# Closing windows: layer-norm statistics, Newton step and normalisation re-spread over the four chunks of a window on Scalar and Vector

A Trainium2 kernel in raw Bass, reviewed for correctness before it was run.

## The reference

~~~python
import numpy as np
import jax
import jax.numpy as jnp
def _softmax(x, axis=-1):
    return jax.nn.softmax(x, axis=axis)
def _gelu(x):
    return jax.nn.gelu(x, approximate=True)
def _silu(x):
    return jax.nn.silu(x)
def _sigmoid(x):
    return jax.nn.sigmoid(x)
def _layernorm(x, axis=-1, eps=1e-05):
    m = jnp.mean(x, axis=axis, keepdims=True)
    v = jnp.var(x, axis=axis, keepdims=True)
    return (x - m) / jnp.sqrt(v + eps)
def _scatter_add(tgt, idx, src, axis=0):
    return tgt.at[idx].add(src)
def _segment_sum(src, seg, n):
    return jax.ops.segment_sum(src, seg, n)
kernel_name = 'mk_adj_resnorm_d1_adj_r2_3fdbcf'
def setup_inputs(seed: int=0):
    np.random.seed(seed)
    _w = jnp.asarray
    def _rec_inputs():
        import jax
        import jax.numpy as jnp
        _gk = jax.random.key(seed)
        x = -0.000929 + 1 * jax.random.normal(jax.random.fold_in(_gk, 1), (8192, 128), jnp.float32)
        _a = jax.random.bernoulli(jax.random.fold_in(_gk, 2), 0.000976562, (8192, 8192))
        _a = jnp.logical_or(_a, jnp.eye(8192, dtype=bool))
        _af = _a.astype(jnp.float32)
        _af = _af * jax.random.uniform(jax.random.fold_in(_gk, 3), (8192, 8192), jnp.float32, 0.05, 1)
        adj = _af
        return (x, adj)
    x, adj = _rec_inputs()
    def _L0_gnn_setup():
        import jax, jax.numpy as jnp
        import numpy as np
        N = 4096
        D = 128
        key = jax.random.key(seed)
        kx, ka, kw1, kw2 = jax.random.split(key, 4)
        x = jax.random.normal(kx, (N, D), dtype=jnp.float32)
        A = jax.random.uniform(ka, (N, N), dtype=jnp.float32)
        s = 0.05
        W1 = jax.random.normal(kw1, (D, D), dtype=jnp.float32) * s
        b1 = jnp.zeros((D,), dtype=jnp.float32)
        W2 = jax.random.normal(kw2, (D, D), dtype=jnp.float32) * s
        b2 = jnp.zeros((D,), dtype=jnp.float32)
        return {'x': x, 'A': A, 'W1': W1, 'b1': b1, 'W2': W2, 'b2': b2}
    _L0_gnn_all = _L0_gnn_setup()
    _L0_gnn_in = {k: v for k, v in _L0_gnn_all.items() if k in ('W1', 'b1', 'W2', 'b2')}
    del _L0_gnn_all
    return {'x': x, 'adj': adj, 'L0_gnn_W1': _L0_gnn_in['W1'], 'L0_gnn_b1': _L0_gnn_in['b1'], 'L0_gnn_W2': _L0_gnn_in['W2'], 'L0_gnn_b2': _L0_gnn_in['b2']}
def reference(x, adj, L0_gnn_W1, L0_gnn_b1, L0_gnn_W2, L0_gnn_b2):
    import jax
    import jax.numpy as jnp
    def _L0_gnn_ref(x, A, W1, b1, W2, b2):
        import jax, jax.numpy as jnp
        import numpy as np
        N = 4096
        D = 128
        h = jax.nn.relu(jnp.matmul(A, jnp.matmul(x, W1)) + b1)
        h = jax.nn.relu(jnp.matmul(A, jnp.matmul(h, W2)) + b2)
        return h
    x = _layernorm(x + _L0_gnn_ref(x, adj, L0_gnn_W1, L0_gnn_b1, L0_gnn_W2, L0_gnn_b2), axis=-1)
    return x
_drawn_inputs = setup_inputs
def setup_inputs(seed=0):
    import zlib
    import numpy as np
    out = dict(_drawn_inputs(seed))
    spreads = {'L0_gnn_b1': (0.0, 0.1), 'L0_gnn_b2': (0.0, 0.1)}
    factors = {}
    for name, (base, spread) in spreads.items():
        noise = np.random.default_rng([zlib.crc32(name.encode()), seed]).standard_normal(out[name].shape)
        drawn = base * np.exp(spread * noise) if base else spread * noise
        out[name] = jnp.asarray(drawn.astype(out[name].dtype))
    for name, factor in factors.items():
        out[name] = (out[name] * factor).astype(out[name].dtype)
    return out
~~~

## The kernel before

This version passed the check below.

~~~python
from contextlib import ExitStack
import concourse.bass as bass
from concourse import mybir
ALU = mybir.AluOpType
ACT = mybir.ActivationFunctionType
F32 = mybir.dt.float32
F32R = mybir.dt.float32r
P = 128
D = 128
BLOCK = 512
TILES = BLOCK // P
HALF = 2
CHUNKS = TILES // HALF
RING = 4
GROUP = 2
LAGS = 6
ALIGN = 32
EARLY = 4
EPS = 1e-5
LAYER1, FUSED, AGAIN = "layer1", "fused", "again"
def row_plan(phase, blocks):
    known = GROUP * phase
    own, ahead = list(range(known, known + GROUP)), list(range(known + GROUP, blocks))
    single = [(LAYER1, None, kb) for kb in (ahead[:-1] + own + ahead[-1:] if phase else own + ahead)]
    again = [(AGAIN, q, kb) for q in range(phase) for kb in range(known - GROUP, known)]
    fused = [(FUSED, None, kb) for kb in range(known)]
    begin = single[:-2][:2]
    light = begin + again + single[len(begin):-2]
    paired = len(light) - (EARLY if GROUP * (phase + 1) == blocks else 0)
    plan, used = [], 0
    for n, block in enumerate(light):
        plan.append(block)
        while used < min(len(fused), len(fused) * (n + 1) // paired):
            plan.append(fused[used])
            used += 1
    return plan + single[-2:]
def kept_column(j, c, blocks):
    return blocks - 2 * HALF * (c + 1) + j * HALF
def columns_kept(phase, blocks):
    return sum(GROUP * (phase + 1) <= kept_column(0, c, blocks) for c in range(GROUP))
class Row:
    def __init__(self, phase, blocks):
        self.phase, self.start = phase, GROUP * phase
        self.chunks = [(kind, q, kb, half) for kind, q, kb in row_plan(phase, blocks) for half in range(CHUNKS)]
        self.first, self.last = {}, {}
        for n, (kind, q, _, _) in enumerate(self.chunks):
            sums = {LAYER1: ["one"], FUSED: ["one", "two"], AGAIN: [q]}[kind]
            for s in sums:
                self.first.setdefault(s, n)
                self.last[s] = n
        self.leaving = sorted((s for s in self.last if s != "one"), key=lambda s: self.last[s])
        assert all(self.last[s] + RING < len(self.chunks) for s in self.leaving)
        assert len(self.chunks) % RING == 0
        self.last_of_column = {kb: n for n, (kind, _, kb, _) in enumerate(self.chunks) if kind == FUSED}
        self.keeps = {n: kb - self.start for n, (kind, _, kb, _) in enumerate(self.chunks)
                      if kind == LAYER1 and kb - self.start < columns_kept(phase, blocks)}
        self.rereads = {n: kb - self.start + GROUP for n, (kind, q, kb, _) in enumerate(self.chunks)
                        if kind == AGAIN and q == phase - 1
                        and kb - self.start + GROUP < columns_kept(phase - 1, blocks)}
        loaded = [n for n in range(len(self.chunks)) if n not in self.rereads]
        self.loads = [sum(m % RING == s for m in loaded) for s in range(RING)]
        self.loads_before = {n: sum(m % RING == n % RING for m in loaded if m < n) for n in loaded}
        self.load_after = {}
        for n in loaded:
            after = [m for m in loaded if m < n and m % RING == n % RING] or [n - RING]
            if n in self.keeps:
                after += [m for m, c in self.rereads.items() if c == self.keeps[n]
                          and self.chunks[m][3] == self.chunks[n][3]]
                assert max(after) < n
            self.load_after[n] = max(after)
    def leaving_before(self, n):
        return [s for s in self.leaving if self.last[s] + RING == n]
    def row_of(self, q, r):
        return r + (GROUP * q - self.start)
def gnn_kernel(nc, a_t, x_t, w1, b1, w2, b2, ident, out):
    blocks = x_t.shape[1] // BLOCK
    phases = blocks // GROUP
    rows = [Row(p, blocks) for p in range(phases)]
    per_row = [len(r.chunks) for r in rows]
    in_dram = blocks * CHUNKS
    begins = [GROUP * sum(per_row[:p]) for p in range(phases + 1)]
    leaves = [GROUP * sum(len(r.leaving) for r in rows[:p]) for p in range(phases + 1)]
    loads_begin = [[GROUP * sum(r.loads[s] for r in rows[:p]) for s in range(RING)] for p in range(phases + 1)]
    early = range(2 * GROUP, blocks - GROUP, 2)
    closing = [(kb, half) for kb in range(blocks - GROUP, blocks) for half in range(CHUNKS)]
    assert len(closing) == RING and blocks % 2 == 0 and GROUP == HALF == 2 and BLOCK == HALF * CHUNKS * P
    with ExitStack() as ctx:
        def sb(name, shape, dt=F32):
            return ctx.enter_context(nc.sbuf_tensor(name, shape, dt))
        def psum(name, shape):
            return ctx.enter_context(nc.psum_tensor(name, shape, F32))
        def sem(name):
            return ctx.enter_context(nc.semaphore(name))
        base_of_y = -(-nc.sbuf_base // ALIGN) * ALIGN
        y_hi = sb("y_hi", [P, blocks, BLOCK], F32R)
        y_lo = sb("y_lo", [P, blocks, BLOCK], F32R)
        z_hi = sb("z_hi", [P, blocks, BLOCK], F32R)
        z_lo = sb("z_lo", [P, blocks, BLOCK], F32R)
        size = blocks * BLOCK * mybir.dt.size(F32)
        y_place = [nc.alloc_sbuf_tensor_at(f"y_place{h}", [P, blocks, BLOCK], F32, offset=base_of_y + h * size)
                   for h in range(CHUNKS)]
        z_place = [nc.alloc_sbuf_tensor_at(f"z_place{h}", [P, blocks, BLOCK], F32, offset=base_of_y + (2 + h) * size)
                   for h in range(CHUNKS)]
        a_raw = sb("a_raw", [P, RING, HALF, BLOCK])
        a_hi = sb("a_hi", [P, RING, HALF, BLOCK], F32R)
        a_lo = sb("a_lo", [P, RING, HALF, BLOCK], F32R)
        side = sb("side", [P, blocks, BLOCK])
        row_t = sb("row_t", [P, 2, BLOCK])
        x_again = sb("x_again", [P, 2, BLOCK])
        result = sb("result", [P, 2, BLOCK])
        w1_sb = sb("w1_sb", [P, D])
        w2_sb = sb("w2_sb", [P, D])
        id_sb = sb("id_sb", [P, P])
        bias = sb("bias", [P, 2])
        stats = sb("stats", [P, TILES, 6])
        mean_var = sb("mean_var", [P, TILES, 2])
        eps = sb("eps", [P, 1])
        deviation = sb("deviation", [P, TILES])
        guess = sb("guess", [P, TILES])
        newton = sb("newton", [P, TILES])
        inverse = sb("inverse", [P, TILES])
        shift = sb("shift", [P, TILES])
        one = psum("one", [P, 2, BLOCK])
        two = psum("two", [P, BLOCK])
        again = psum("again", [P, 2, BLOCK])
        small = psum("small", [P, 2, BLOCK])
        w1_in, weights_in, eps_set = sem("w1_in"), sem("weights_in"), sem("eps_set")
        x_in = [sem(f"x_in{g}") for g in range(blocks)]
        a_in = [sem(f"a_in{s}") for s in range(RING)]
        early_in = sem("early_in")
        kept_waits = sem("kept_waits")
        a_hi_made = sem("a_hi_made")
        a_lo_made = sem("a_lo_made")
        a_used = sem("a_used")
        y_summed, y_hi_made, y_lo_made = sem("y_summed"), sem("y_hi_made"), sem("y_lo_made")
        h1_made = sem("h1_made")
        z_summed, z_hi_made, z_lo_made = sem("z_summed"), sem("z_hi_made"), sem("z_lo_made")
        two_left = sem("two_left")
        h2_summed, h2_made = sem("h2_summed"), sem("h2_made")
        x_again_in = [sem(f"x_again_in{s}") for s in range(2)]
        residual_made, turned, measured = sem("residual_made"), sem("turned"), sem("measured")
        variance_made, rooted, inverted = sem("variance_made"), sem("rooted"), sem("inverted")
        shift_made, result_made = sem("shift_made"), sem("result_made")
        stored = [sem(f"stored{s}") for s in range(2)]
        def turns(eng, turn):
            for p, row in enumerate(rows):
                if p in (0, phases - 1):
                    for j in range(GROUP):
                        turn(row, j * per_row[p] + begins[p], j + row.start, p > 0 or j > 0)
                    continue
                with eng.Fori(0, GROUP) as j:
                    turn(row, j * per_row[p] + begins[p], j + row.start, True)
        def windows(eng, window):
            def at(w):
                window(w, w % 2, lambda lag: 0 <= w - lag < blocks)
            for w in range(LAGS):
                at(w)
            with eng.Fori(LAGS // 2, blocks // 2 - 1) as i:
                for parity in range(2):
                    window(i * 2 + parity, parity, lambda lag: True)
            for w in range(blocks - 2, blocks + LAGS):
                at(w)
        def closing_base(w):
            return w * len(closing) + begins[phases]
        def kept(j, c, half):
            return z_place[half][:, bass.ds(kept_column(j, c, blocks), HALF), :]
        def from_y(column, half):
            return y_place[half][:, bass.ds(column, HALF), :]
        def raw(n, row, r):
            _, _, kb, half = row.chunks[n]
            if n in row.keeps or n in row.rereads:
                return kept(r - row.start, row.keeps.get(n, row.rereads.get(n)), half)
            if row.phase == phases - 1 and r == blocks - 1 and kb >= blocks - GROUP:
                return from_y((kb - (blocks - GROUP)) * HALF, half)
            return a_raw[:, n % RING, :, :]
        def is_early(parity, w, n):
            kb = closing[n][0]
            return parity == 0 and kb == blocks - GROUP and (w in early if isinstance(w, int) else True)
        def is_last(w):
            return isinstance(w, int) and w == blocks - 1
        def windows_with(n, w, parity):
            if n >= CHUNKS:
                return w
            if isinstance(w, int):
                return w - sum(e < w for e in early)
            return (w - parity) // 2 + early[0] // 2
        def raw_closing(n, w, parity):
            kb, half = closing[n]
            if is_last(w):
                return from_y((kb - (blocks - GROUP)) * HALF, half)
            return from_y(w, half) if is_early(parity, w, n) else a_raw[:, n % RING, :, :]
        block = ctx.enter_context(nc.Block())
        @block.sync
        def _(sp):
            def load(n, place, chunk, after=None):
                if after is not None:
                    sp.wait_ge(a_lo_made, after)
                sp.dma_start(place, a_t[chunk, :, :, :]).then_inc(a_in[n % RING], 16)
            def load_x(kb):
                sp.dma_start(side[:, kb, :], x_t[:, kb * BLOCK:(kb + 1) * BLOCK]).then_inc(x_in[kb], 16)
            def turn(row, base, r, later):
                if not later:
                    sp.dma_start(w1_sb[:, :], w1).then_inc(w1_in, 16)
                    load_x(0)
                    load_x(1)
                last = row.phase == phases - 1 and r == blocks - 1
                for n, (kind, q, kb, half) in enumerate(row.chunks):
                    of = row.row_of(q, r) if kind == AGAIN else r
                    for w in early:
                        if last and n == min(row.last_of_column[w + 1] + 2 * RING, len(row.chunks) - 1):
                            sp.wait_ge(a_used, base + row.last_of_column[w + 1] + 1)
                            for h in range(CHUNKS):
                                sp.dma_start(from_y(w, h), a_t[w * in_dram + CHUNKS * (blocks - GROUP) + h, :, :, :])\
                                    .then_inc(early_in, 16)
                    if last and kind == LAYER1 and half == 0:
                        column = (kb - (blocks - GROUP)) * HALF + 1
                        sp.wait_ge(a_used, base + row.last_of_column[column] + 1)
                    if n not in row.rereads:
                        load(n, raw(n, row, r), of * in_dram + (CHUNKS * kb + half),
                             None if not later and n < RING else base + (row.load_after[n] + 1))
                    if not later and n == 0:
                        sp.dma_start(w2_sb[:, :], w2).then_inc(weights_in, 16)
                        sp.dma_start(bias[:, 0:1], b1).then_inc(weights_in, 16)
                        sp.dma_start(bias[:, 1:2], b2).then_inc(weights_in, 16)
                        sp.dma_start(id_sb[:, :], ident).then_inc(weights_in, 16)
                    if not later and half == 0 and kb + 2 < blocks:
                        load_x(kb + 2)
            turns(sp, turn)
            def window(w, parity, has):
                for n, (kb, half) in enumerate(closing):
                    if has(0) and not is_last(w) and not is_early(parity, w, n):
                        skipped = parity == 1 and n < CHUNKS and (not isinstance(w, int) or w - 1 in early)
                        load(n, a_raw[:, n % RING, :, :], w * in_dram + (CHUNKS * kb + half),
                             None if skipped else closing_base(w) + (n - RING + 1))
                    if n == 3 and has(5):
                        sp.wait_ge(result_made, w - 4)
                        sp.dma_start(out[w - 5, :, :], result[:, 1 - parity, :]).then_inc(stored[1 - parity], 16)
                    if n == 3 and has(2):
                        if has(4):
                            sp.wait_ge(residual_made, w - 3)
                        sp.dma_start(x_again[:, parity, :], x_t[:, bass.ds((w - 2) * BLOCK, BLOCK)])\
                            .then_inc(x_again_in[parity], 16)
            windows(sp, window)
            for parity in range(2):
                sp.wait_ge(stored[parity], 16 * (blocks // 2))
        @block.scalar
        def _(act):
            def round_chunk(n, base, place, loads, in_register=False, first=False):
                if loads is not None:
                    act.wait_ge(a_in[n % RING], loads)
                if not first:
                    act.wait_ge(a_used, base + (n - RING + 1))
                if in_register:
                    act.sem_inc(kept_waits, 1)
                nc.scalar.copy(a_hi[:, n % RING, :, :], place).then_inc(a_hi_made, 1)
            def round_y(kb):
                act.wait_ge(y_summed, kb + 1)
                nc.scalar.copy(y_hi[:, kb, :], small[:, kb % 2, :]).then_inc(y_hi_made, 1)
            def round_z(r):
                act.wait_ge(z_summed, r + 1)
                nc.scalar.copy(z_hi[:, bass.ds(r, 1), :], small[:, 0:1, :]).then_inc(z_hi_made, 1)
            def relu_h2(r):
                act.wait_ge(h2_summed, r + 1)
                h2_t = side[:, bass.ds(r, 1), :]
                nc.scalar.activation(h2_t, h2_t, ACT.Relu, bias=bias[:, 1:2]).then_inc(h2_made, 1)
            nc.scalar.preload_act_table(ACT.Sqrt)
            def turn(row, base, r, later):
                for n in range(len(row.chunks)):
                    if later and n == 6:
                        round_z(r - 1)
                    if not later and n < 2:
                        round_y(n)
                    if not later and n >= 5 and n % 2 == 1:
                        round_y(n // 2)
                    loads = None
                    if n not in row.rereads:
                        before = (r - row.start) * row.loads[n % RING] + loads_begin[row.phase][n % RING]
                        loads = before * 16 + 16 * (row.loads_before[n] + 1)
                    round_chunk(n, base, raw(n, row, r), loads, n in row.keeps and not isinstance(r, int),
                                not later and n < RING)
            turns(act, turn)
            def window(w, parity, has):
                for n in range(len(closing)):
                    if n == 0 and has(1) and not has(2):
                        round_z(blocks - 1)
                    if n == 1 and has(0) and has(2) or n == 0 and not has(0) and has(1):
                        relu_h2(w - 2)
                    if n == 2 and has(4):
                        act.wait_ge(shift_made, w - 3)
                        if has(6):
                            act.wait_ge(stored[parity], w * 8 - (32 + 8 * parity))
                    if n >= 2 and has(4):
                        for t in range(TILES // 2 * (n - 2), TILES // 2 * (n - 1)):
                            cols = slice(t * D, (t + 1) * D)
                            scaled = nc.scalar.activation(result[:, parity, cols], one[:, parity, cols], ACT.Identity,
                                                          scale=inverse[:, t:t + 1], bias=shift[:, t:t + 1])
                        if n == 3:
                            scaled.then_inc(result_made, 1)
                    if n == 3 and not has(0) and has(1):
                        relu_h2(w - 1)
                    if n == 3 and has(3):
                        if not has(4):
                            act.wait_ge(eps_set, 1)
                        act.wait_ge(variance_made, w - 2)
                        nc.scalar.activation(deviation[:, :], mean_var[:, :, 1], ACT.Sqrt, bias=eps[:, 0:1])\
                            .then_inc(rooted, 1)
                    if has(0):
                        if is_last(w):
                            loads = None
                        elif is_early(parity, w, n):
                            loads = None
                            if isinstance(w, int) and w == early[0]:
                                act.wait_ge(early_in, 16 * CHUNKS * len(early))
                        else:
                            loads = (windows_with(n, w, parity) + (loads_begin[phases][n] + 1)) * 16
                        round_chunk(n, closing_base(w), raw_closing(n, w, parity), loads)
            windows(act, window)
        @block.vector
        def _(dve):
            def rest_of_chunk(n, base, place):
                dve.wait_ge(a_hi_made, base + (n + 1))
                nc.vector.tensor_tensor(a_lo[:, n % RING, :, :], place, a_hi[:, n % RING, :, :],
                                        ALU.subtract).then_inc(a_lo_made, 1)
            def rest_of_y(kb):
                dve.wait_ge(y_hi_made, kb + 1)
                nc.vector.tensor_tensor(y_lo[:, kb, :], small[:, kb % 2, :], y_hi[:, kb, :],
                                        ALU.subtract).then_inc(y_lo_made, 1)
            def rest_of_z(r):
                dve.wait_ge(z_hi_made, r + 1)
                nc.vector.tensor_tensor(z_lo[:, bass.ds(r, 1), :], small[:, 0:1, :], z_hi[:, bass.ds(r, 1), :],
                                        ALU.subtract).then_inc(z_lo_made, 1)
            def make_h1(r, chunks, parity):
                dve.wait_ge(weights_in, 64)
                dve.wait_ge(a_used, chunks)
                nc.vector.tensor_scalar(row_t[:, 0, :], one[:, parity, :], bias[:, 0:1], 0.0, ALU.add, ALU.max)\
                    .then_inc(h1_made, 1)
            def take_out(s, row, base, r):
                dve.wait_ge(a_used, base + (row.last[s] + 1))
                of = r if s == "two" else row.row_of(s, r)
                total = side[:, bass.ds(of, 1), :]
                part = two[:, None, :] if s == "two" else again[:, s % 2:s % 2 + 1, :]
                if s == "two" or row.phase == 1:
                    nc.vector.tensor_copy(total, part).then_inc(two_left, 1)
                else:
                    nc.vector.tensor_tensor(total, part, total, ALU.add).then_inc(two_left, 1)
            nc.vector.memset(eps[:, :], EPS).then_inc(eps_set, 1)
            dve.wait_ge(eps_set, 1)
            nc.vector.memset(shift[:, :], 0.0).then_inc(two_left, 1)
            def turn(row, base, r, later):
                for n in range(len(row.chunks)):
                    if later and n == 3:
                        make_h1(r - 1, base, bass.ds((r - 1) % 2, 1))
                    if later and n == 6:
                        rest_of_z(r - 1)
                    if not later and n < 2:
                        rest_of_y(n)
                    if not later and n >= 5 and n % 2 == 1:
                        rest_of_y(n // 2)
                    for s in row.leaving_before(n):
                        take_out(s, row, base, r)
                    rest_of_chunk(n, base, raw(n, row, r))
            turns(dve, turn)
            def window(w, parity, has):
                for n in range(len(closing)):
                    if n == 3 and has(0) and not has(1):
                        make_h1(blocks - 1, begins[phases], slice((blocks - 1) % 2, (blocks - 1) % 2 + 1))
                    if n == 0 and has(1) and not has(2):
                        rest_of_z(blocks - 1)
                    if n == 0 and has(4):
                        dve.wait_ge(rooted, w - 3)
                        if has(5):
                            dve.wait_ge(result_made, w - 4)
                        nc.vector.reciprocal(guess[:, :], deviation[:, :]).then_inc(inverted, 1)
                        dve.wait_ge(inverted, w * 4 - 15)
                        nc.vector.scalar_tensor_tensor(out=newton[:, :], in0=mean_var[:, :, 1], scalar=EPS,
                                                       in1=guess[:, :], op0=ALU.add, op1=ALU.mult)\
                            .then_inc(inverted, 1)
                        dve.wait_ge(inverted, w * 4 - 14)
                        nc.vector.scalar_tensor_tensor(out=newton[:, :], in0=newton[:, :], scalar=-0.5,
                                                       in1=guess[:, :], op0=ALU.mult, op1=ALU.mult)\
                            .then_inc(inverted, 1)
                        dve.wait_ge(inverted, w * 4 - 13)
                        nc.vector.scalar_tensor_tensor(out=inverse[:, :], in0=newton[:, :], scalar=1.5,
                                                       in1=guess[:, :], op0=ALU.add, op1=ALU.mult)\
                            .then_inc(inverted, 1)
                        dve.wait_ge(inverted, w * 4 - 12)
                        nc.vector.scalar_tensor_tensor(out=shift[:, :], in0=mean_var[:, :, 0], scalar=-1.0,
                                                       in1=inverse[:, :], op0=ALU.mult, op1=ALU.mult)\
                            .then_inc(shift_made, 1)
                    if n == 1 and has(3):
                        dve.wait_ge(turned, w - 2)
                        for t in range(TILES):
                            last = nc.vector.bn_stats(stats[:, t, :], one[:, 1 - parity, t * D:(t + 1) * D])
                        last.then_inc(measured, 1)
                        dve.wait_ge(measured, w - 2)
                    if n == (3 if has(0) else 0) and has(1):
                        dve.wait_ge(a_used, closing_base(w))
                        total = side[:, bass.ds(w - 1, 1), :]
                        nc.vector.tensor_tensor(total, again[:, 1 - parity:2 - parity, :], total, ALU.add)\
                            .then_inc(h2_summed, 1)
                    if has(0):
                        rest_of_chunk(n, closing_base(w), raw_closing(n, w, parity))
                    if n == 1 and has(3):
                        for t in range(TILES):
                            last = nc.vector.bn_aggr(mean_var[:, t, :], stats[:, t, :])
                        last.then_inc(variance_made, 1)
            windows(dve, window)
        @block.gpsimd
        def _(pool):
            pool.wait_ge(z_summed, blocks)
            pool.wait_ge(weights_in, 64)
            def add_x(r, parity, first=False):
                if not first:
                    pool.wait_ge(turned, r - 1)
                pool.wait_ge(h2_made, r + 1)
                pool.wait_ge(x_again_in[parity], r * 8 + (16 - 8 * parity))
                nc.gpsimd.tensor_tensor(row_t[:, parity:parity + 1, :], side[:, bass.ds(r, 1), :],
                                        x_again[:, parity:parity + 1, :], ALU.add).then_inc(residual_made, 1)
            add_x(0, 0, True)
            add_x(1, 1, True)
            with pool.Fori(1, blocks // 2) as i:
                for parity in range(2):
                    add_x(i * 2 + parity, parity)
        @block.tensor
        def _(pe):
            def sum_chunk(n, base, targets, half, kb):
                slot = n % RING
                pe.wait_ge(a_lo_made, base + (n + 1))
                for t in range(HALF):
                    k = (HALF * half + t) * P
                    for total, hi, lo, begins_here, ends_here in targets:
                        nc.tensor.matmul(total, lo[:, kb, k:k + P], a_hi[:, slot, t, :],
                                         start=begins_here and t == 0, stop=False)
                        nc.tensor.matmul(total, hi[:, kb, k:k + P], a_hi[:, slot, t, :], start=False, stop=False)
                        last = nc.tensor.matmul(total, hi[:, kb, k:k + P], a_lo[:, slot, t, :], start=False,
                                                stop=ends_here and t == HALF - 1)
                last.then_inc(a_used, 1)
            def sum_y(kb):
                pe.wait_ge(x_in[kb], 16)
                for t in range(TILES):
                    last = nc.tensor.matmul(small[:, kb % 2, t * D:(t + 1) * D], side[:, kb, t * P:(t + 1) * P],
                                            w1_sb[:, :], start=True, stop=True)
                last.then_inc(y_summed, 1)
            def sum_z(r):
                pe.wait_ge(weights_in, 64)
                pe.wait_ge(h1_made, r + 1)
                for t in range(TILES):
                    last = nc.tensor.matmul(small[:, 0, t * D:(t + 1) * D], row_t[:, 0, t * P:(t + 1) * P],
                                            w2_sb[:, :], start=True, stop=True)
                last.then_inc(z_summed, 1)
            def turn(row, base, r, later):
                if not later:
                    pe.wait_ge(w1_in, 16)
                    sum_y(0)
                    sum_y(1)
                left = (r - row.start) * len(row.leaving) + (leaves[row.phase] + 1)
                parity = r % 2 if row.phase == 0 else pe.snap(r % 2)
                for n, (kind, q, kb, half) in enumerate(row.chunks):
                    targets = []
                    if kind in (LAYER1, FUSED):
                        if not later and half == 0:
                            pe.wait_ge(y_lo_made, kb + 1)
                        targets.append((one[:, bass.ds(parity, 1), :], y_hi, y_lo,
                                        n == row.first["one"], n == row.last["one"]))
                    if kind == FUSED:
                        if n == row.first["two"]:
                            pe.wait_ge(two_left, left)
                        targets.append((two[:, :], z_hi, z_lo, n == row.first["two"], n == row.last["two"]))
                    if kind == AGAIN:
                        if n == row.first[q]:
                            pe.wait_ge(two_left, left + (row.leaving.index(q - 2) + 1 if q >= 2 else 0))
                        targets.append((again[:, q % 2, :], z_hi, z_lo, n == row.first[q], n == row.last[q]))
                    if kind in (FUSED, AGAIN) and half == 0:
                        pe.wait_ge(z_lo_made, kb + 1)
                    sum_chunk(n, base, targets, half, kb)
                    if later and n == 1:
                        sum_z(r - 1)
                    if not later and half == CHUNKS - 1 and kb + 2 < blocks:
                        sum_y(kb + 2)
            turns(pe, turn)
            def window(w, parity, has):
                for n, (kb, half) in enumerate(closing):
                    if has(0):
                        if n == 0 and has(2):
                            pe.wait_ge(h2_summed, w - 1)
                        elif n == 0:
                            pe.wait_ge(two_left, leaves[phases] + 1)
                        if kb == blocks - 1 and half == 0 and not has(1):
                            pe.wait_ge(z_lo_made, blocks)
                        sum_chunk(n, closing_base(w), [(again[:, parity, :], z_hi, z_lo, n == 0, n == RING - 1)],
                                  half, kb)
                        if n == 1 and not has(1):
                            sum_z(blocks - 1)
                    if n == 3 and has(2):
                        pe.wait_ge(residual_made, w - 1)
                        if has(4):
                            pe.wait_ge(result_made, w - 3)
                        for t in range(TILES):
                            last = nc.tensor.transpose(one[:, parity, t * D:(t + 1) * D],
                                                       row_t[:, parity, t * P:(t + 1) * P], id_sb[:, :])
                        last.then_inc(turned, 1)
            windows(pe, window)
def kernel(x, adj, L0_gnn_W1, L0_gnn_b1, L0_gnn_W2, L0_gnn_b2):
    import numpy as np
    import concourse.bacc as bacc
    from concourse.bass_utils import run_bass_kernel_spmd
    n = adj.shape[0]
    blocks = n // BLOCK
    a_t = np.asarray(adj).reshape(blocks, BLOCK, blocks, CHUNKS, HALF, P).transpose(0, 2, 3, 5, 4, 1)
    arrays = {
        "a_t": np.ascontiguousarray(a_t).reshape(blocks * blocks * CHUNKS, P, HALF, BLOCK),
        "x_t": np.ascontiguousarray(np.asarray(x).T),
        "w1": np.asarray(L0_gnn_W1),
        "b1": np.asarray(L0_gnn_b1).reshape(D, 1),
        "w2": np.asarray(L0_gnn_W2),
        "b2": np.asarray(L0_gnn_b2).reshape(D, 1),
        "ident": np.eye(P, dtype=np.float32),
    }
    nc = bacc.Bacc("TRN2", target_bir_lowering=False, num_devices=1, dynamic_dma_scratch_size=2048)
    ins = [nc.dram_tensor(name, a.shape, F32, kind="ExternalInput").ap() for name, a in arrays.items()]
    out = nc.dram_tensor("out", (blocks, P, BLOCK), F32, kind="ExternalOutput").ap()
    gnn_kernel(nc, *ins, out)
    result = run_bass_kernel_spmd(nc, [arrays], core_ids=[0]).results[0]["out"]
    return np.asarray(result).reshape(blocks, P, TILES, D).transpose(0, 2, 1, 3).reshape(n, D)
~~~

## The change

The layer-norm tail of each closing window is spread out so that Scalar and Vector round and split each adjacency chunk sooner. Scalar now rounds its chunk before the layer-norm work, and normalises a block in two halves: one at the end of window w, the other after the first chunk of window w+1. Vector spreads the steps of the reciprocal square root chain over the chunks, which fills its self-waits with other work. `mean_var` gets two slots so that one block's statistics survive while the next block's are written, and the square root goes straight into `guess`, which frees `deviation`.

~~~diff
--- before.py
+++ after.py
@@ -112,11 +112,10 @@
         w2_sb = sb("w2_sb", [P, D])
         id_sb = sb("id_sb", [P, P])
         bias = sb("bias", [P, 2])
         stats = sb("stats", [P, TILES, 6])
-        mean_var = sb("mean_var", [P, TILES, 2])
+        mean_var = sb("mean_var", [P, 2, TILES, 2])
         eps = sb("eps", [P, 1])
-        deviation = sb("deviation", [P, TILES])
         guess = sb("guess", [P, TILES])
         newton = sb("newton", [P, TILES])
         inverse = sb("inverse", [P, TILES])
         shift = sb("shift", [P, TILES])
@@ -262,8 +261,14 @@
             def relu_h2(r):
                 act.wait_ge(h2_summed, r + 1)
                 h2_t = side[:, bass.ds(r, 1), :]
                 nc.scalar.activation(h2_t, h2_t, ACT.Relu, bias=bias[:, 1:2]).then_inc(h2_made, 1)
+            def normalise(parity, half):
+                for t in range(TILES // 2 * half, TILES // 2 * (half + 1)):
+                    cols = slice(t * D, (t + 1) * D)
+                    scaled = nc.scalar.activation(result[:, parity, cols], one[:, parity, cols], ACT.Identity,
+                                                  scale=inverse[:, t:t + 1], bias=shift[:, t:t + 1])
+                return scaled
             nc.scalar.preload_act_table(ACT.Sqrt)
             def turn(row, base, r, later):
                 for n in range(len(row.chunks)):
                     if later and n == 6:
@@ -284,27 +289,10 @@
                     if n == 0 and has(1) and not has(2):
                         round_z(blocks - 1)
                     if n == 1 and has(0) and has(2) or n == 0 and not has(0) and has(1):
                         relu_h2(w - 2)
-                    if n == 2 and has(4):
-                        act.wait_ge(shift_made, w - 3)
-                        if has(6):
-                            act.wait_ge(stored[parity], w * 8 - (32 + 8 * parity))
-                    if n >= 2 and has(4):
-                        for t in range(TILES // 2 * (n - 2), TILES // 2 * (n - 1)):
-                            cols = slice(t * D, (t + 1) * D)
-                            scaled = nc.scalar.activation(result[:, parity, cols], one[:, parity, cols], ACT.Identity,
-                                                          scale=inverse[:, t:t + 1], bias=shift[:, t:t + 1])
-                        if n == 3:
-                            scaled.then_inc(result_made, 1)
                     if n == 3 and not has(0) and has(1):
                         relu_h2(w - 1)
-                    if n == 3 and has(3):
-                        if not has(4):
-                            act.wait_ge(eps_set, 1)
-                        act.wait_ge(variance_made, w - 2)
-                        nc.scalar.activation(deviation[:, :], mean_var[:, :, 1], ACT.Sqrt, bias=eps[:, 0:1])\
-                            .then_inc(rooted, 1)
                     if has(0):
                         if is_last(w):
                             loads = None
                         elif is_early(parity, w, n):
@@ -313,8 +301,21 @@
                                 act.wait_ge(early_in, 16 * CHUNKS * len(early))
                         else:
                             loads = (windows_with(n, w, parity) + (loads_begin[phases][n] + 1)) * 16
                         round_chunk(n, closing_base(w), raw_closing(n, w, parity), loads)
+                    if n == 3 and has(3):
+                        if not has(4):
+                            act.wait_ge(eps_set, 1)
+                        act.wait_ge(variance_made, w - 2)
+                        nc.scalar.activation(guess[:, :], mean_var[:, 1 - parity, :, 1], ACT.Sqrt, bias=eps[:, 0:1])\
+                            .then_inc(rooted, 1)
+                    if n == 3 and has(4):
+                        act.wait_ge(shift_made, w - 3)
+                        if has(6):
+                            act.wait_ge(stored[parity], w * 8 - (32 + 8 * parity))
+                        normalise(parity, 0)
+                    if n == 0 and has(5):
+                        normalise(1 - parity, 1).then_inc(result_made, 1)
             windows(act, window)
         @block.vector
         def _(dve):
             def rest_of_chunk(n, base, place):
@@ -342,8 +343,13 @@
                 if s == "two" or row.phase == 1:
                     nc.vector.tensor_copy(total, part).then_inc(two_left, 1)
                 else:
                     nc.vector.tensor_tensor(total, part, total, ALU.add).then_inc(two_left, 1)
+            def add_sums(w, parity):
+                dve.wait_ge(a_used, closing_base(w))
+                total = side[:, bass.ds(w - 1, 1), :]
+                nc.vector.tensor_tensor(total, again[:, 1 - parity:2 - parity, :], total, ALU.add)\
+                    .then_inc(h2_summed, 1)
             nc.vector.memset(eps[:, :], EPS).then_inc(eps_set, 1)
             dve.wait_ge(eps_set, 1)
             nc.vector.memset(shift[:, :], 0.0).then_inc(two_left, 1)
             def turn(row, base, r, later):
@@ -365,46 +371,48 @@
                     if n == 3 and has(0) and not has(1):
                         make_h1(blocks - 1, begins[phases], slice((blocks - 1) % 2, (blocks - 1) % 2 + 1))
                     if n == 0 and has(1) and not has(2):
                         rest_of_z(blocks - 1)
+                    if n == (3 if has(0) else 0) and has(1):
+                        add_sums(w, parity)
                     if n == 0 and has(4):
                         dve.wait_ge(rooted, w - 3)
-                        if has(5):
-                            dve.wait_ge(result_made, w - 4)
-                        nc.vector.reciprocal(guess[:, :], deviation[:, :]).then_inc(inverted, 1)
+                        nc.vector.reciprocal(guess[:, :], guess[:, :]).then_inc(inverted, 1)
+                    if n == 1 and has(4):
                         dve.wait_ge(inverted, w * 4 - 15)
-                        nc.vector.scalar_tensor_tensor(out=newton[:, :], in0=mean_var[:, :, 1], scalar=EPS,
+                        nc.vector.scalar_tensor_tensor(out=newton[:, :], in0=mean_var[:, parity, :, 1], scalar=EPS,
                                                        in1=guess[:, :], op0=ALU.add, op1=ALU.mult)\
                             .then_inc(inverted, 1)
+                    if n == 2 and has(4):
                         dve.wait_ge(inverted, w * 4 - 14)
                         nc.vector.scalar_tensor_tensor(out=newton[:, :], in0=newton[:, :], scalar=-0.5,
                                                        in1=guess[:, :], op0=ALU.mult, op1=ALU.mult)\
                             .then_inc(inverted, 1)
+                    if n == 2 and has(3):
+                        dve.wait_ge(turned, w - 2)
+                        for t in range(TILES):
+                            last = nc.vector.bn_stats(stats[:, t, :], one[:, 1 - parity, t * D:(t + 1) * D])
+                        last.then_inc(measured, 1)
+                    if n == 2 and has(4):
+                        if has(5):
+                            dve.wait_ge(result_made, w - 4)
                         dve.wait_ge(inverted, w * 4 - 13)
                         nc.vector.scalar_tensor_tensor(out=inverse[:, :], in0=newton[:, :], scalar=1.5,
                                                        in1=guess[:, :], op0=ALU.add, op1=ALU.mult)\
                             .then_inc(inverted, 1)
+                    if n == 3 and has(3):
+                        dve.wait_ge(measured, w - 2)
+                    if n == 3 and has(4):
                         dve.wait_ge(inverted, w * 4 - 12)
-                        nc.vector.scalar_tensor_tensor(out=shift[:, :], in0=mean_var[:, :, 0], scalar=-1.0,
+                        nc.vector.scalar_tensor_tensor(out=shift[:, :], in0=mean_var[:, parity, :, 0], scalar=-1.0,
                                                        in1=inverse[:, :], op0=ALU.mult, op1=ALU.mult)\
                             .then_inc(shift_made, 1)
-                    if n == 1 and has(3):
-                        dve.wait_ge(turned, w - 2)
+                    if n == 3 and has(3):
                         for t in range(TILES):
-                            last = nc.vector.bn_stats(stats[:, t, :], one[:, 1 - parity, t * D:(t + 1) * D])
-                        last.then_inc(measured, 1)
-                        dve.wait_ge(measured, w - 2)
-                    if n == (3 if has(0) else 0) and has(1):
-                        dve.wait_ge(a_used, closing_base(w))
-                        total = side[:, bass.ds(w - 1, 1), :]
-                        nc.vector.tensor_tensor(total, again[:, 1 - parity:2 - parity, :], total, ALU.add)\
-                            .then_inc(h2_summed, 1)
+                            last = nc.vector.bn_aggr(mean_var[:, 1 - parity, t, :], stats[:, t, :])
+                        last.then_inc(variance_made, 1)
                     if has(0):
                         rest_of_chunk(n, closing_base(w), raw_closing(n, w, parity))
-                    if n == 1 and has(3):
-                        for t in range(TILES):
-                            last = nc.vector.bn_aggr(mean_var[:, t, :], stats[:, t, :])
-                        last.then_inc(variance_made, 1)
             windows(dve, window)
         @block.gpsimd
         def _(pool):
             pool.wait_ge(z_summed, blocks)
~~~

## The check

The check is the build for the chip, then a run in the instruction-level simulator with its race detector on. The run must end, and the outputs must be finite and agree with the reference within bounds. The ways it can end:

A. it passes
B. a data race: two accesses to the same memory (SBUF, PSUM or DRAM) that nothing orders, a PSUM bank conflict among them
C. a semaphore race: a wait that different increments can meet, or an increment or clear that is not ordered with a wait and can change what the wait sees
D. deadlock or hang: instructions wait on each other for ever, whether the build finds the cycle, the simulator stops, or the run times out
E. NaN or inf turns up in an output or on the way
F. wrong values: finite, but they differ from the reference by more than the check allows
G. a read of memory that was never written or still holds another tile's data, or an access out of bounds
H. the build refuses the kernel: no space, an operand or instruction that the hardware rules do not allow, or a check of the builder such as low-precision accumulation
I. the chip stops the program with an error

## The review, before the run

Sizes: `blocks` = 16, so w runs over 0..5, 6..13 (in the `Fori`) and 14..21. Block r is summed in window r, transposed in r+2, measured and rooted in r+3, and normalised in r+4 (half 0) and r+5 (half 1).

**`result_made` now arrives a window later (main deadlock suspect).**
- The increment is at n==0 of window w under `has(5)`, bringing the count to w-4.
- PE at (w,3) waits for w-3, so it waits on Scalar at (w+1,0).
- Scalar gets there after `round_chunk(0)`, which needs `a_used` at `closing_base(w)+1`. PE gave that before its wait. The load for (w+1,0) needs only `a_lo_made` at `closing_base(w)+1`.
- Scalar (w,3) needs `variance_made` and `shift_made` from Vector (w,3), both issued before `rest_of_chunk(3)`.
- Vector (w,2) needs `turned` ≥ w-2 from PE (w-1,3), hence Scalar (w,0), which is already past.
- SP (w,3) and Vector (w,2) wait for w-4, met by Scalar (w,0).
- Every chain descends, so there is no cycle.

**Tail.**
- w=16: `add_sums` runs first at n==0, so `relu_h2(15)` at n==3 is served. PE needs 13, given at (17,0).
- w=17: PE needs 14, given at (18,0).
- w=19: half 0 of block 15 waits for `stored[1]` ≥ 112, which is seven stores (blocks 1 to 13).
- w=20: half 1 brings the count to 16, and SP stores in the same window. The last wait of 128 per slot holds.

**`guess`, shared by Scalar and Vector (least trust).**
- Scalar overwrites it at (w,3) after `variance_made` ≥ w-2.
- Its last reader is the `inverse` instruction at (w,2). Vector waits `inverted` ≥ 4w-12 before `shift`, and `bn_aggr` follows that wait.
- Four increments per block give 4(w-4)+4 = 4w-12, exactly the `inverse` completion. The read is therefore ordered before Scalar's write.
- At w=3 there is no earlier reader. The in-place reciprocal waits on `rooted`.

**`mean_var`.**
- `bn_aggr` in window w writes slot `1 - parity`. Window w+1 reads it as slot `parity`, the same slot.
- Scalar's read ends before `rooted`, which Vector waits for in w+1. The slot is rewritten in w+2.
- The last `shift` read precedes later Vector instructions whose `inverted` increments are waited for. The slots are disjoint eight-word ranges.
- Vector's own read after write goes through `variance_made`, Scalar and `rooted`.

**`inverse` and `shift`.**
- Half 1 reads them at (w+1,0). `inverse` is rewritten at (w+1,2) after `result_made` ≥ w-3, which covers both halves. `shift` is rewritten later still.

**PSUM `one`.**
- Half 1 at (w,0) reads bank `1 - parity` for block w-5. `bn_stats` at (w,2) reads that bank for block w-3.
- Between them PE transposes into the bank, after `result_made` ≥ w-4 and before `turned`. The two readers are ordered.
- Half 0 reads the other bank, and PE waits for both halves before replacing it.

**`result`.** Half 0 waits for 8w-32-8·parity on `stored`, the count of earlier stores of that slot. The store waits for the increment on half 1's last instruction. Scalar is in order, so half 0 is covered.

**`stats`, `newton`.** `measured` is waited for before `bn_aggr`. Each Newton step waits for its own count: 4w-15, -14, -13, -12.

**Unchanged.** Chunk ring, early chunks, `a_in` counts, `again`, `side`, `x_again` and `row_t` keep their waits. Moving `add_sums` to the front of its slot only publishes `h2_summed` sooner.

**Space.** `mean_var` grows by 32 bytes per partition and the 16-byte `deviation` goes. If allocations round up to 32 bytes the total is equal; otherwise it grows by 16. Tensors come to about 227,050 bytes, against 229,376 less 2,048 of scratch. That is tight but fits.

**Semaphores and numerics.** Each touched compute semaphore still has one incrementing engine. The arithmetic is the same expression on the same block's values, and no address is read before its write.

Chances: A 90%, B 4%, C 1%, D 2%, E 0.5%, F 1%, G 0.5%, H 1%, I 0%.
Forecast: A.

## The result

The version passed the check.

## An earlier try

An earlier version of this change failed with a data race:

~~~text
RaceCondition: Single-core race (core 0)
WRITE(mean_var) without proper synchronization with prior op READ(mean_var) which is DVE instruction #896, but this WRITE is only synchronized with DVE instructions through #893.
Prior Instruction I-8406 : DVE TensorScalarPtr wait:S[inverted]>=4 out=[dt.float32@shift_set:[[4, 128], [1, 4]]] in=[dt.float32@mean_var_set:[[8, 128], [2, 4]], -1, dt.float32@inverse_set:[[4, 128], [1, 4]]] op0=AluOpType.mult reverse0=False op1=AluOpType.mult reverse1=False apply_transpose=False is_tensor_scalar_addr=False is_scalar_tensor_tensor=True is_tensor_tensor_scan=False negate_second_output=False  update:S[shift_made]++1
Current Instruction I-8407 : DVE BNStatsAggregate out=[dt.float32@mean_var_set:[[8, 128], [1, 2]]] in=[dt.float32@stats_set:[[24, 128], [1, 6]]] 
~~~

From that version to this one:

~~~diff
--- before.py
+++ after.py
@@ -113,9 +113,8 @@
         id_sb = sb("id_sb", [P, P])
         bias = sb("bias", [P, 2])
         stats = sb("stats", [P, TILES, 6])
-        mean_var = sb("mean_var", [P, TILES, 2])
+        mean_var = sb("mean_var", [P, 2, TILES, 2])
         eps = sb("eps", [P, 1])
-        deviation = sb("deviation", [P, TILES])
         guess = sb("guess", [P, TILES])
         newton = sb("newton", [P, TILES])
         inverse = sb("inverse", [P, TILES])
@@ -307,7 +306,7 @@
                         if not has(4):
                             act.wait_ge(eps_set, 1)
                         act.wait_ge(variance_made, w - 2)
-                        nc.scalar.activation(deviation[:, :], mean_var[:, :, 1], ACT.Sqrt, bias=eps[:, 0:1])\
+                        nc.scalar.activation(guess[:, :], mean_var[:, 1 - parity, :, 1], ACT.Sqrt, bias=eps[:, 0:1])\
                             .then_inc(rooted, 1)
                     if n == 3 and has(4):
                         act.wait_ge(shift_made, w - 3)
@@ -377,10 +376,10 @@
                         add_sums(w, parity)
                     if n == 0 and has(4):
                         dve.wait_ge(rooted, w - 3)
-                        nc.vector.reciprocal(guess[:, :], deviation[:, :]).then_inc(inverted, 1)
+                        nc.vector.reciprocal(guess[:, :], guess[:, :]).then_inc(inverted, 1)
                     if n == 1 and has(4):
                         dve.wait_ge(inverted, w * 4 - 15)
-                        nc.vector.scalar_tensor_tensor(out=newton[:, :], in0=mean_var[:, :, 1], scalar=EPS,
+                        nc.vector.scalar_tensor_tensor(out=newton[:, :], in0=mean_var[:, parity, :, 1], scalar=EPS,
                                                        in1=guess[:, :], op0=ALU.add, op1=ALU.mult)\
                             .then_inc(inverted, 1)
                     if n == 2 and has(4):
@@ -404,12 +403,12 @@
                         dve.wait_ge(measured, w - 2)
                     if n == 3 and has(4):
                         dve.wait_ge(inverted, w * 4 - 12)
-                        nc.vector.scalar_tensor_tensor(out=shift[:, :], in0=mean_var[:, :, 0], scalar=-1.0,
+                        nc.vector.scalar_tensor_tensor(out=shift[:, :], in0=mean_var[:, parity, :, 0], scalar=-1.0,
                                                        in1=inverse[:, :], op0=ALU.mult, op1=ALU.mult)\
                             .then_inc(shift_made, 1)
                     if n == 3 and has(3):
                         for t in range(TILES):
-                            last = nc.vector.bn_aggr(mean_var[:, t, :], stats[:, t, :])
+                            last = nc.vector.bn_aggr(mean_var[:, 1 - parity, t, :], stats[:, t, :])
                         last.then_inc(variance_made, 1)
                     if has(0):
                         rest_of_chunk(n, closing_base(w), raw_closing(n, w, parity))
~~~

## Which parts matter

Each of these was run through the same check:

- the change without its part at lines 382 to 406 (from `dve.wait_ge(inverted, w * 4 - 13)`) of the kernel before: was refused by the build ("AssertionError: bn_aggr output free size must be 2, got 8 /   line 415, in _: windows(dve, window) /   line 156, in windows: at(w)")

## Why

**`mean_var`: the earlier try decides this place.** That try kept one slot. The tool reported that `bn_aggr` writes `mean_var` while the `shift` instruction before it may still be reading. The quoted read carries `wait:S[inverted]>=4`. By `dve.wait_ge(inverted, w * 4 - 12)` that value belongs to w = 4, the first window in which `has(4)` and `has(3)` both hold.

That wait covers Vector only through the `inverse` instruction. After it come the chunk-2 subtraction, the sum in `add_sums`, and `shift`. If waits standing alone are not numbered, `inverse` is #893 and `shift` is #896, which fits the message.

The kernel before had the same pair of accesses in one slot and passed. There `shift` was issued before `bn_stats`, so `dve.wait_ge(measured, w - 2)` on the later `bn_stats` also covered it. Moving `bn_stats` ahead of `inverse` and `shift` took that cover away.

The passing version adds no wait between the two. It separates the addresses: `shift` reads `mean_var[:, parity, :, 0]` and `bn_aggr` writes `mean_var[:, 1 - parity, t, :]`. The slot just read is rewritten one window later. By then the next `inverted` wait covers a Vector instruction issued after that `shift`.

**`guess`: the Sqrt overwrites what Newton reads.**
- Scalar writes `guess` at (w,3) after `act.wait_ge(variance_made, w - 2)`.
- The last reader is `inverse` at (w,2). Four increments per block make its count 4(w-4)+4 = 4w-12.
- Vector waits for that count before `shift` and `bn_aggr`, and `bn_aggr` raises `variance_made`. The read is therefore over first.
- Raising `variance_made` ahead of `inverse` would let Sqrt overwrite `guess` under its reader (not run).

**`inverse` and `shift` across the window edge.** Half 1 of block w-5 reads them at (w,0) and raises `result_made` to w-4. Vector waits for exactly that before it writes `inverse` at (w,2), and `shift` follows. In windows 5 to 18 the `turned` wait that comes before it in (w,2) already implies that count, because PE at (w-1,3) waits for `result_made` at w-4 before it raises `turned`. At w = 19 Vector has no `turned` wait, and without the `result_made` wait it could replace `inverse` and `shift` while half 1 of block 14 still needs them (not run).

**PSUM `one`.** From w = 4 on, PE refills a bank only after `pe.wait_ge(result_made, w - 3)`. That value now arrives at Scalar's (w+1,0), after both halves of the block have been read. `bn_stats` then waits for `turned`, and Scalar's next read of that bank waits for a `shift` issued after that `bn_stats`, so Scalar and Vector do not read that bank together.

**No cycle.** Scalar's wait on `shift_made` now stands after `round_chunk` of chunk 3. In Vector's code order `rest_of_chunk` of chunk 2 comes first, then `shift` at n == 3. Had Scalar's wait stayed at n == 2, before `round_chunk` of chunk 2, Vector would wait at chunk 2 for `a_hi_made` from Scalar. Scalar would wait for a `shift` that lies further on in Vector's code, and both would stop (not run).

**The run with a part left out.** Without lines 382 to 406 the old `bn_aggr(mean_var[:, t, :], …)` meets the four-dimensional tensor. One index then leaves 4 × 2 values, and the build reports `bn_aggr output free size must be 2, got 8`. This shows only that the new shape and the new indices belong together. It says nothing about ordering.

**Not settled.** The step from the earlier try also merged `deviation` into `guess`. No run separates the two, so it is not shown whether the 16 bytes were needed for space. The `guess`, `inverse` and PSUM orders rest on the code and on the clean pass.

## On a chip

The pass says nothing about speed, which the re-spreading is about; nothing shown measures it. The Trainium skill's page "VectorE: DVE Perf Modes" warns of a trn2 fault in which dense semaphore increments from one engine can deadlock another, and nothing shown tells whether the simulator models it.

## The review in hindsight

The forecast was right. The deciding step for `mean_var` was "`bn_aggr` in window w writes slot `1 - parity`. Window w+1 reads it as slot `parity`, the same slot", together with "The slots are disjoint eight-word ranges". That is the property whose absence made the earlier try race.

The count for `guess` was also worked out fully: 4(w-4)+4 against the wait for 4w-12. The delayed `result_made` was followed through the tail with real numbers.

One emphasis is off. The review named `guess` as the place of least trust, although `guess` is covered by a counted wait. The pair that really has no wait between its two instructions is `shift` and then `bn_aggr` in one trip, which only the slot index keeps apart. The review did not say that moving `bn_stats` earlier had removed the old cover from `measured`. Comparing which instruction each Vector self-wait follows, before and after the change, would have shown it.

## What to carry to other kernels

When instructions on one engine are reordered, list for every self-wait which earlier instructions it covered before and which it covers now: a wait on a later instruction may have been protecting an unrelated read. In the earlier try, the race detector did not accept issue order on Vector as protection of a read from the overwrite that followed it. Where a second slot takes the place of the lost wait, check that the next write to the same slot is behind waits that cover every read of it, on every engine. When a tensor gains a dimension, check every index into it.
